# Gated cross-attention blocks with ternary feed-forward, latent attention and routed experts

A Trainium2 kernel in Tile, and a series of changes to it. Each change is traced through the code, then its result is given.

The kernel keeps all eight batches of `x` in `x_sb` and updates them in place through four passes over the batches: `xattn0`, a ternary feed-forward `ffn0`, `xattn1`, and a last loop with latent attention and experts. TensorE does the products and transposes into PSUM tags `mm`, `sc`, `pt` and `av`; VectorE and ScalarE move the results to SBUF, apply softmax, norms and activations, and add the gated results to `x_sb`. Weights go through sixteen 8 KiB slots of tag `w`, activations through seven 4 KiB slots of `t4` and six 2 KiB slots of `h2`, and row statistics through the tags of `small`. `in_turn` issues the first stage of head or expert `i` before the second stage of `i - 1`. Semaphores are generated from the tile accesses, and a slot passes to a new tile only when every access of the old one is done.

## The inputs

The reference program's inputs, by name, type and shape:

~~~text
x: float32 [8, 256, 512]
ctx_2048: float32 [8, 256, 512]
g_xattn: float32 [2]
g_ffn: float32 [2]
L0_xattn_q_w: float32 [512, 512]
L0_xattn_q_b: float32 [512]
L0_xattn_k_w: float32 [512, 512]
L0_xattn_k_b: float32 [512]
L0_xattn_v_w: float32 [512, 512]
L0_xattn_v_b: float32 [512]
L0_xattn_k_img_w: float32 [512, 512]
L0_xattn_k_img_b: float32 [512]
L0_xattn_v_img_w: float32 [512, 512]
L0_xattn_v_img_b: float32 [512]
L0_xattn_o_w: float32 [512, 512]
L0_xattn_o_b: float32 [512]
L0_xattn_norm_q_w: float32 [512]
L0_xattn_norm_k_w: float32 [512]
L0_xattn_norm_k_img_w: float32 [512]
L0_ffn_w_gate: float32 [2048, 512]
L0_ffn_w_up: float32 [2048, 512]
L0_ffn_w_down: float32 [512, 2048]
L0_ffn_ln_weight: float32 [2048]
L1_xattn_Wq: float32 [512, 2048]
L1_xattn_Wk: float32 [512, 2048]
L1_xattn_Wv: float32 [512, 2048]
L1_xattn_Wo: float32 [2048, 512]
L1_ffn_ln1_w: float32 [512]
L1_ffn_ln2_w: float32 [512]
L1_ffn_kv_d_w: float32 [512, 128]
L1_ffn_q_d_w: float32 [512, 128]
L1_ffn_k_u_w: float32 [128, 256]
L1_ffn_v_u_w: float32 [128, 512]
L1_ffn_q_u_w: float32 [128, 256]
L1_ffn_rope_k_w: float32 [512, 256]
L1_ffn_rope_q_w: float32 [128, 256]
L1_ffn_o_w: float32 [512, 512]
L1_ffn_sh_gate: float32 [512, 256]
L1_ffn_sh_up: float32 [512, 256]
L1_ffn_sh_down: float32 [256, 512]
L1_ffn_r_gate: float32 [7, 512, 256]
L1_ffn_r_up: float32 [7, 512, 256]
L1_ffn_r_down: float32 [7, 256, 512]
L1_ffn_router_w: float32 [512, 7]
L1_ffn_router_b: float32 [7]
~~~

## The kernel

This version passes the check below.

~~~python
import math
from contextlib import ExitStack
import concourse.bass as bass
import concourse.tile as tile
from concourse import mybir
from concourse.masks import make_identity
from concourse._compat import with_exitstack
F32 = mybir.dt.float32
BF16 = mybir.dt.bfloat16
AF = mybir.ActivationFunctionType
ALU = mybir.AluOpType
AX = mybir.AxisListType
P = 128
B, S, D = 8, 256, 512
ND = D // P
NT = S // P
NH = 16
FF = 2048
NE = 8
MAGIC = 12582912.0
MASKED = -1.0e30
@with_exitstack
def flamingo_kernel(ctx: ExitStack, tc: tile.TileContext, a: dict, out: bass.AP):
    nc = tc.nc
    const = ctx.enter_context(tc.tile_pool(name="const", bufs=1))
    xpool = ctx.enter_context(tc.tile_pool(name="x", bufs=1))
    wpool = ctx.enter_context(tc.tile_pool(name="w", bufs=16))
    tpool = ctx.enter_context(tc.tile_pool(name="t4", bufs=7))
    hpool = ctx.enter_context(tc.tile_pool(name="h2", bufs=6))
    small = ctx.enter_context(tc.tile_pool(name="small", bufs=2))
    psum = ctx.enter_context(tc.tile_pool(name="ps", bufs=2, space=bass.MemoryType.PSUM))
    def unit(shape, name, dtype=F32):
        return wpool.tile(shape, dtype, tag="w", name=name)
    def t4(shape, name, dtype=F32):
        return tpool.tile(shape, dtype, tag="t4", name=name)
    def h2(shape, name, dtype=F32):
        return hpool.tile(shape, dtype, tag="h2", name=name)
    def sm(shape, tag, bufs=2):
        return small.tile(shape, F32, tag=tag, name=tag, bufs=bufs)
    def ps(tag, shape, name, dtype=F32):
        bufs = 1 if tag == "av" else 2
        return psum.tile(shape, dtype, tag=tag, name=name, bufs=bufs)
    ident = const.tile([P, P], F32, tag="ident", name="ident")
    make_identity(nc, ident)
    identb = const.tile([P, P], BF16, tag="identb", name="identb")
    nc.vector.tensor_copy(identb, ident)
    ones = const.tile([P, P], F32, tag="ones", name="ones")
    nc.vector.memset(ones, 1.0)
    maskf = h2([P, P], "maskf")
    nc.gpsimd.memset(maskf, 0.0)
    nc.gpsimd.affine_select(
        out=maskf, in_=maskf, pattern=[[-1, P]], base=0, channel_multiplier=1,
        compare_op=ALU.is_ge, fill=MASKED,
    )
    maskb = const.tile([P, P], BF16, tag="maskb", name="maskb")
    nc.vector.tensor_copy(maskb, maskf)
    def fixed(value, tag):
        t = const.tile([P, 1], F32, tag=tag, name=tag)
        nc.vector.memset(t, value)
        return t
    eps5 = fixed(1e-5, "eps5")
    eps6 = fixed(1e-6, "eps6")
    nmagic = fixed(-MAGIC, "nmagic")
    x_sb = xpool.tile([P, B * NT, D], F32, tag="x", name="x_sb")
    def load_x(b):
        nc.gpsimd.dma_start(
            out=x_sb[:, b * NT : (b + 1) * NT, :], in_=a["x"][b].rearrange("(t p) d -> p t d", p=P)
        )
    def load_ctx(b, name):
        t = t4([P, ND, S], f"ctxT_{name}{b}")
        nc.gpsimd.dma_start(out=t, in_=a["ctxT"][b])
        return t
    def load_unit(src, shape, name):
        t = unit(shape, name)
        nc.sync.dma_start(out=t, in_=src)
        return t
    gates = const.tile([P, 4], F32, tag="gates", name="gates")
    nc.gpsimd.dma_start(out=gates[:, 0:2], in_=a["g_xattn"].partition_broadcast(P))
    nc.gpsimd.dma_start(out=gates[:, 2:4], in_=a["g_ffn"].partition_broadcast(P))
    tg = const.tile([P, 4], F32, tag="tg", name="tg")
    nc.scalar.activation(tg, gates, AF.Tanh)
    tg_x0, tg_x1, tg_f0, tg_f1 = (tg[:, i : i + 1] for i in range(4))
    load_x(0)
    def inv_sqrt(src, n, tag, eps, scale=1.0):
        r = sm([P, n], tag)
        nc.scalar.activation(r, src, AF.Sqrt, bias=eps, scale=scale)
        ri = sm([P, n], tag + "i")
        nc.vector.reciprocal(ri, r)
        return ri
    def layernorm(b, name):
        stats = sm([P, NT, 6], "bnst")
        mv = sm([P, NT, 2], "bnmv")
        for t in range(NT):
            nc.vector.bn_stats(stats[:, t, :], x_sb[:, b * NT + t, :])
            nc.vector.bn_aggr(mv[:, t, :], stats[:, t, :])
        r = inv_sqrt(mv[:, :, 1], NT, "lnr", eps5)
        xn = t4([P, NT, D], f"xn_{name}{b}")
        for t in range(NT):
            nc.vector.tensor_scalar(
                xn[:, t, :], x_sb[:, b * NT + t, :], mv[:, t, 0:1], r[:, t : t + 1],
                ALU.subtract, ALU.mult,
            )
        return xn
    def transposed(src, name):
        dst = t4([P, ND, S], name)
        for cp in range(ND // 2):
            pt = ps("pt", [P, 2, S], f"{name}_p{cp}")
            for c in range(2):
                for t in range(NT):
                    lo = (2 * cp + c) * P
                    nc.tensor.transpose(pt[:, c, t * P : (t + 1) * P], src[:, t, lo : lo + P], ident)
            if cp % 2 == 0:
                nc.vector.tensor_copy(dst[:, 2 * cp : 2 * cp + 2, :], pt)
            else:
                nc.scalar.copy(dst[:, 2 * cp : 2 * cp + 2, :], pt)
        return dst
    def linear(xT, w, t, name, tag="mm"):
        p = ps(tag, [P, D], name)
        for c in range(ND):
            nc.tensor.matmul(
                p, lhsT=xT[:, c, t * P : (t + 1) * P], rhs=w[:, c, :], start=(c == 0), stop=(c == ND - 1)
            )
        return p
    def sums_of_squares(src, name):
        ss = sm([P, NT], "ss")
        for t in range(NT):
            junk = h2([P, D], f"sq_{name}{t}")
            nc.scalar.activation(junk, src[:, t, :], AF.Square, accum_out=ss[:, t : t + 1])
        return ss
    def softmax(sc, widths, name):
        nm = sm([P, NT], "nm", 4)
        su = sm([P, NT], "su", 4)
        rs = sm([P, NT], "rs", 4)
        if len(set(widths)) == 1:
            nc.vector.tensor_reduce(nm, sc, AX.X, ALU.max, negate=True)
        else:
            for t, n in enumerate(widths):
                nc.vector.tensor_reduce(nm[:, t : t + 1], sc[:, t, :n], AX.X, ALU.max, negate=True)
        pr = h2([P, NT, S], name)
        for t, n in enumerate(widths):
            nc.scalar.activation(
                pr[:, t, :n], sc[:, t, :n], AF.Exp, bias=nm[:, t : t + 1], accum_out=su[:, t : t + 1]
            )
        nc.vector.reciprocal(rs, su)
        for t, n in enumerate(widths):
            nc.vector.tensor_scalar(pr[:, t, :n], pr[:, t, :n], rs[:, t : t + 1], None, ALU.mult)
        return pr
    def probs_transposed(pr, on_scalar, name):
        pt = ps("pt", [P, NT, S], f"{name}_p")
        for kc in range(NT):
            for t in range(NT):
                nc.tensor.transpose(
                    pt[:, kc, t * P : (t + 1) * P], pr[:, t, kc * P : (kc + 1) * P], ident
                )
        pT = h2([P, NT, S], name)
        if on_scalar:
            nc.scalar.copy(pT, pt)
        else:
            nc.vector.tensor_copy(pT, pt)
        return pT
    def in_turn(n, first, second):
        held = None
        for i in range(n):
            new = first(i)
            if held is not None:
                second(i - 1, held)
            held = new
        second(n - 1, held)
    wq0, wk0, wv0, wo0 = (
        load_unit(a[n], [P, ND, D], n) for n in ("L0_q_w", "L0_k_img_w", "L0_v_img_w", "L0_o_w")
    )
    rows1 = unit([P, 4, D], "rows1")
    rows2 = unit([P, 4, D], "rows2")
    bias_of = {}
    for i, n in enumerate(("q_b", "k_img_b", "v_img_b", "o_b", "norm_q_w", "norm_k_img_w")):
        row = (rows1 if i < 4 else rows2)[:, i % 4, :]
        nc.sync.dma_start(out=row, in_=a["L0_" + n].partition_broadcast(P))
        bias_of[n] = row
    head_scale0 = 1.0 / math.sqrt(32.0)
    tern = {n: [] for n in ("gate", "up", "down")}
    wscale = {}
    def load_tern(n):
        return [load_unit(a["L0_w_" + n][i], [P, FF], f"w_{n}{i}") for i in range(4)]
    def tern_mean(n, staged):
        sums = sm([P, 4], "wsum")
        for i, t in enumerate(staged):
            nc.vector.tensor_reduce(sums[:, i : i + 1], t, AX.X, ALU.add, apply_absolute_value=True)
        total = sm([P, 1], "wtot")
        nc.vector.tensor_reduce(total, sums, AX.X, ALU.add)
        p = ps("mm", [P, 1], f"wmean_{n}")
        nc.tensor.matmul(p, lhsT=ones, rhs=total, start=True, stop=True)
        step = const.tile([P, 1], F32, tag=f"step_{n}", name=f"step_{n}")
        nc.vector.tensor_scalar(step, p, 1.0 / (D * FF), 1e-5, ALU.mult, ALU.max)
        inv = const.tile([P, 1], F32, tag=f"inv_{n}", name=f"inv_{n}")
        nc.vector.reciprocal(inv, step)
        wscale[n] = step
        return inv
    def tern_quantize(n, staged, inv):
        for i, t in enumerate(staged):
            if i % 2 == 0:
                tern[n].append(unit([P, 2, FF], f"tern_{n}{i // 2}", BF16))
            nc.vector.tensor_scalar(t, t, inv, 1.0, ALU.mult, ALU.min)
            nc.vector.tensor_scalar(t, t, -1.0, MAGIC, ALU.max, ALU.add)
            nc.scalar.activation(tern[n][-1][:, i % 2, :], t, AF.Identity, bias=nmagic)
    def xattn0(b):
        xn = layernorm(b, "A")
        ctxT = load_ctx(b, "A")
        xnT = transposed(xn, f"xnT_A{b}")
        ss = sm([P, 2 * NT], "ssqk")
        toks = []
        for i, (src, w, bias) in enumerate(((xnT, wq0, "q_b"), (ctxT, wk0, "k_img_b"))):
            tok = t4([P, NT, D], f"tok_A{b}_{i}")
            for t in range(NT):
                p = linear(src, w, t, f"lin_A{b}_{i}{t}")
                nc.vector.tensor_tensor(tok[:, t, :], p, bias_of[bias], ALU.add)
                junk = h2([P, D], f"sq_A{b}_{i}{t}")
                j = i * NT + t
                nc.scalar.activation(junk, tok[:, t, :], AF.Square, accum_out=ss[:, j : j + 1])
            toks.append(tok)
        r = inv_sqrt(ss, 2 * NT, "rqk", eps6, 1.0 / D)
        nc.vector.tensor_scalar(r[:, 0:NT], r[:, 0:NT], head_scale0, None, ALU.mult)
        heads = []
        for i, weight in enumerate(("norm_q_w", "norm_k_img_w")):
            for t in range(NT):
                j = i * NT + t
                nc.vector.scalar_tensor_tensor(
                    toks[i][:, t, :], toks[i][:, t, :], r[:, j : j + 1], bias_of[weight], ALU.mult, ALU.mult
                )
            heads.append(transposed(toks[i], f"hT_A{b}_{i}"))
        qT, kT = heads
        v = t4([P, NT, D], f"v_A{b}")
        for t in range(NT):
            p = linear(ctxT, wv0, t, f"v_A{b}_{t}")
            nc.vector.tensor_tensor(v[:, t, :], p, bias_of["v_img_b"], ALU.add)
        av = ps("av", [P, ND, S], f"av_A{b}")
        def scores(h):
            c, j = h // 4, 32 * (h % 4)
            sc = ps("sc", [P, NT, S], f"sc_A{b}_{h}")
            for t in range(NT):
                nc.tensor.matmul(
                    sc[:, t, :], lhsT=qT[j : j + 32, c, t * P : (t + 1) * P], rhs=kT[j : j + 32, c, :],
                    start=True, stop=True,
                )
            return softmax(sc, (S, S), f"pr_A{b}_{h}")
        def values(h, pr):
            c, j = h // 4, 32 * (h % 4)
            pT = probs_transposed(pr, h % 2 == 0, f"pT_A{b}_{h}")
            for kc in range(NT):
                nc.tensor.matmul(
                    av[j : j + 32, c, :], lhsT=v[:, kc, h * 32 : h * 32 + 32], rhs=pT[:, kc, :],
                    start=(kc == 0), stop=(kc == NT - 1),
                )
        in_turn(NH, scores, values)
        oT = t4([P, ND, S], f"oT_A{b}")
        nc.scalar.copy(oT[:, 0:2, :], av[:, 0:2, :])
        nc.vector.tensor_copy(oT[:, 2:4, :], av[:, 2:4, :])
        for t in range(NT):
            p = linear(oT, wo0, t, f"o_A{b}_{t}")
            y = h2([P, D], f"y_A{b}_{t}")
            nc.vector.tensor_tensor(y, p, bias_of["o_b"], ALU.add)
            xt = x_sb[:, b * NT + t, :]
            nc.vector.scalar_tensor_tensor(xt, y, tg_x0, xt, ALU.mult, ALU.add)
    staged = {}
    inverse = {}
    for b in range(B):
        if b + 1 < B:
            load_x(b + 1)
        n = ("gate", "up", "down")[min(b // 2, 2)]
        if b < 6:
            if b % 2 == 0:
                staged[n] = load_tern(n)
            else:
                inverse[n] = tern_mean(n, staged[n])
        xattn0(b)
        if b < 6 and b % 2 == 1:
            tern_quantize(n, staged.pop(n), inverse[n])
    lnw = load_unit(a["L0_ln_weight"].partition_broadcast(P), [P, FF], "lnw")
    order1 = [(n, g) for g in range(4) for n in ("Wq", "Wk", "Wv", "Wo")]
    w1 = {}
    def load_w1(keys):
        for n, g in keys:
            w1[n, g] = load_unit(a["L1_" + n][g], [P, 4, D], f"{n}{g}")
    load_w1(order1[:5])
    def quantized(src, n, tag):
        step = sm([P, NT], tag + "d")
        inv = sm([P, NT], tag + "s")
        nc.vector.tensor_scalar(step, src, 1e-5, None, ALU.max)
        nc.vector.reciprocal(inv, step)
        nc.vector.tensor_scalar(inv, inv, 127.0, None, ALU.mult)
        nc.vector.tensor_scalar(step, step, 1.0 / 127.0, None, ALU.mult)
        return step, inv
    def ffn0(b):
        xn = layernorm(b, "B")
        amax = sm([P, NT], "amax1")
        nc.vector.tensor_reduce(amax, xn, AX.X, ALU.max, apply_absolute_value=True)
        step, inv = quantized(amax, D, "q1")
        sg_scale = sm([P, NT], "sgs")
        up_scale = sm([P, NT], "ups")
        nc.vector.tensor_scalar(sg_scale, step, wscale["gate"], None, ALU.mult)
        nc.vector.tensor_scalar(up_scale, step, wscale["up"], None, ALU.mult)
        hs = []
        ss = sm([P, NT], "ssB")
        for t in range(NT):
            nc.vector.tensor_scalar(xn[:, t, :], xn[:, t, :], inv[:, t : t + 1], MAGIC, ALU.mult, ALU.add)
            qi = h2([P, D], f"qi_{b}{t}", BF16)
            nc.scalar.activation(qi, xn[:, t, :], AF.Identity, bias=nmagic)
            pt = ps("pt", [P, ND, P], f"qiT_p{b}{t}", BF16)
            for c in range(ND):
                nc.tensor.transpose(pt[:, c, :], qi[:, c * P : (c + 1) * P], identb)
            qT = h2([P, ND, P], f"qiT_{b}{t}", BF16)
            nc.vector.tensor_scalar(qT, pt, 127.0, -128.0, ALU.min, ALU.max)
            h = unit([P, 4, D], f"h_{b}{t}")
            for ic in range(4):
                pg = ps("mm", [P, D], f"g_{b}{t}{ic}")
                pu = ps("sc", [P, D], f"u_{b}{t}{ic}")
                for p, n in ((pg, "gate"), (pu, "up")):
                    for c in range(ND):
                        nc.tensor.matmul(
                            p, lhsT=qT[:, c, :], rhs=tern[n][c // 2][:, c % 2, ic * D : (ic + 1) * D],
                            start=(c == 0), stop=(c == ND - 1),
                        )
                sg = h2([P, D], f"sg_{b}{t}{ic}")
                nc.scalar.activation(sg, pg, AF.Silu, scale=sg_scale[:, t : t + 1])
                nc.vector.scalar_tensor_tensor(
                    h[:, ic, :], pu, up_scale[:, t : t + 1], sg, ALU.mult, ALU.mult
                )
            sq = t4([P, FF], f"sq_{b}{t}", BF16)
            hf = h.rearrange("p c d -> p (c d)")
            nc.scalar.activation(sq, hf, AF.Square, accum_out=ss[:, t : t + 1])
            hs.append(hf)
        r = inv_sqrt(ss, NT, "rB", eps6, 1.0 / FF)
        amax = sm([P, NT], "amax2")
        for t in range(NT):
            nc.vector.scalar_tensor_tensor(hs[t], hs[t], r[:, t : t + 1], lnw, ALU.mult, ALU.mult)
            nc.vector.tensor_reduce(amax[:, t : t + 1], hs[t], AX.X, ALU.max, apply_absolute_value=True)
        step, inv = quantized(amax, FF, "q2")
        coef = sm([P, NT], "coefB")
        nc.vector.tensor_scalar(coef, step, wscale["down"], tg_f0, ALU.mult, ALU.mult)
        pd = ps("av", [P, NT, D], f"d_{b}")
        for t in range(NT):
            nc.vector.tensor_scalar(hs[t], hs[t], inv[:, t : t + 1], MAGIC, ALU.mult, ALU.add)
            qi = t4([P, FF], f"qh_{b}{t}", BF16)
            nc.scalar.activation(qi, hs[t], AF.Identity, bias=nmagic)
            hT = t4([P, FF // P, P], f"qhT_{b}{t}", BF16)
            for g in range(2):
                pt = ps("pt", [P, 8, P], f"qhT_p{b}{t}{g}", BF16)
                for c in range(8):
                    lo = (8 * g + c) * P
                    nc.tensor.transpose(pt[:, c, :], qi[:, lo : lo + P], identb)
                nc.vector.tensor_scalar(hT[:, 8 * g : 8 * g + 8, :], pt, 127.0, -128.0, ALU.min, ALU.max)
            for c in range(FF // P):
                w = tern["down"][c // 8].rearrange("p a (b d) -> p (a b) d", d=D)
                nc.tensor.matmul(
                    pd[:, t, :], lhsT=hT[:, c, :], rhs=w[:, c % 8, :],
                    start=(c == 0), stop=(c == FF // P - 1),
                )
            xt = x_sb[:, b * NT + t, :]
            nc.vector.scalar_tensor_tensor(xt, pd[:, t, :], coef[:, t : t + 1], xt, ALU.mult, ALU.add)
    for b in range(B):
        ffn0(b)
    load_w1(order1[5:])
    head_scale1 = 1.0 / math.sqrt(128.0)
    def xattn1(b):
        xn = layernorm(b, "C")
        ctxT = load_ctx(b, "C")
        xnT = transposed(xn, f"xnT_C{b}")
        acc = ps("av", [P, NT, D], f"acc_{b}")
        v_of = {}
        def scores(h):
            g, lo = h // 4, (h % 4) * P
            if h % 4 == 0:
                v = t4([P, NT, D], f"v_C{b}_{g}")
                for t in range(NT):
                    p = linear(ctxT, w1["Wv", g], t, f"v_C{b}_{g}{t}")
                    if t == 0:
                        nc.scalar.copy(v[:, t, :], p)
                    else:
                        nc.vector.tensor_copy(v[:, t, :], p)
                v_of[g] = v
            p = ps("mm", [P, 2, S], f"qk_C{b}_{h}")
            for i, (n, src) in enumerate((("Wq", xnT), ("Wk", ctxT))):
                for c in range(ND):
                    nc.tensor.matmul(
                        p[:, i, :], lhsT=w1[n, g][:, c, lo : lo + P], rhs=src[:, c, :],
                        start=(c == 0), stop=(c == ND - 1),
                    )
            qk = h2([P, 2, S], f"qk_{b}_{h}")
            nc.scalar.activation(qk[:, 0, :], p[:, 0, :], AF.Copy, scale=head_scale1)
            nc.vector.tensor_copy(qk[:, 1, :], p[:, 1, :])
            sc = ps("sc", [P, NT, S], f"sc_C{b}_{h}")
            for t in range(NT):
                nc.tensor.matmul(
                    sc[:, t, :], lhsT=qk[:, 0, t * P : (t + 1) * P], rhs=qk[:, 1, :], start=True, stop=True
                )
            return softmax(sc, (S, S), f"pr_C{b}_{h}")
        def values(h, pr):
            g, lo = h // 4, (h % 4) * P
            pT = probs_transposed(pr, h % 2 == 0, f"pT_C{b}_{h}")
            p = ps("mm", [P, S], f"o_C{b}_{h}")
            for kc in range(NT):
                nc.tensor.matmul(
                    p, lhsT=v_of[g][:, kc, lo : lo + P], rhs=pT[:, kc, :], start=(kc == 0), stop=(kc == NT - 1)
                )
            oT = h2([P, S], f"oT_C{b}_{h}")
            nc.scalar.copy(oT, p)
            for t in range(NT):
                nc.tensor.matmul(
                    acc[:, t, :], lhsT=oT[:, t * P : (t + 1) * P], rhs=w1["Wo", g][:, h % 4, :],
                    start=(h == 0), stop=(h == NH - 1),
                )
        in_turn(NH, scores, values)
        for t in range(NT):
            xt = x_sb[:, b * NT + t, :]
            nc.vector.scalar_tensor_tensor(xt, acc[:, t, :], tg_x1, xt, ALU.mult, ALU.add)
    for b in range(B):
        xattn1(b)
    lat = unit([P, 4, D], "lat")
    for i, n in enumerate(("kv_d", "q_d", "q_ur", "k_u")):
        nc.sync.dma_start(out=lat[:, i, :], in_=a["L1_" + n])
    kv_d = lat[:, 0, :].rearrange("p (c l) -> p c l", l=P)
    q_d = lat[:, 1, :].rearrange("p (c l) -> p c l", l=P)
    q_ur, k_u = lat[:, 2, :], lat[:, 3, :]
    rope_k = load_unit(a["L1_rope_k"], [P, ND, D], "rope_k")
    rest = unit([P, 4, D], "rest")
    nc.sync.dma_start(out=rest[:, 0, :], in_=a["L1_v_u"])
    nc.sync.dma_start(out=rest[:, 1, :], in_=a["L1_ln1"].partition_broadcast(P))
    nc.sync.dma_start(out=rest[:, 2, :], in_=a["L1_ln2"].partition_broadcast(P))
    NR = NE - 1
    nc.sync.dma_start(out=rest[:, 3, 0 : ND * NR], in_=a["L1_router_w"])
    nc.sync.dma_start(out=rest[:, 3, ND * NR : ND * NR + NR], in_=a["L1_router_b"].partition_broadcast(P))
    nc.sync.dma_start(out=rest[:, 3, D - P : D], in_=a["rot"])
    rot = rest[:, 3, D - P : D]
    v_u, ln1, ln2 = (rest[:, i, :] for i in range(3))
    router_w = rest[:, 3, 0 : ND * NR].rearrange("p (c e) -> p c e", e=NR)
    router_b = rest[:, 3, ND * NR : ND * NR + NR]
    wo1 = load_unit(a["L1_o_w"], [P, ND, D], "wo1")
    rope_sb = const.tile([P, 2, S], F32, tag="rope", name="rope_sb")
    nc.gpsimd.dma_start(out=rope_sb, in_=a["rope"])
    cos2, sin2 = (rope_sb[:, i : i + 1, :].to_broadcast([P, 2, S]) for i in range(2))
    e_gu, e_d = [], []
    for e in range(NE):
        e_gu.append(load_unit(a["L1_e_gu"][e], [P, 2, ND, S], f"e_gu{e}"))
        if e % 2 == 0:
            two = load_unit(a["L1_e_d"][e // 2], [P, 2, 2, D], f"e_d{e}")
        e_d.append(two[:, e % 2, :, :])
    falling = const.tile([P, NR], F32, tag="falling", name="falling")
    for e in range(NR):
        nc.vector.memset(falling[:, e : e + 1], float(NR - e))
    tg8 = const.tile([P, 1], F32, tag="tg8", name="tg8")
    nc.vector.tensor_scalar(tg8, tg_f1, 1.0 / 8.0, None, ALU.mult)
    def rmsnorm(src, weight, name):
        ss = sums_of_squares(src, name)
        r = inv_sqrt(ss, NT, "rD", eps5, 1.0 / D)
        dst = t4([P, NT, D], name)
        for t in range(NT):
            nc.vector.scalar_tensor_tensor(
                dst[:, t, :], src[:, t, :], r[:, t : t + 1], weight, ALU.mult, ALU.mult
            )
        return dst
    def latent_attention(b, xl):
        xT = transposed(rmsnorm(xl, ln1, f"x1_{b}"), f"x1T_{b}")
        p = ps("mm", [P, 2, S], f"lat_{b}")
        for i, w in enumerate((kv_d, q_d)):
            for c in range(ND):
                nc.tensor.matmul(p[:, i, :], lhsT=w[:, c, :], rhs=xT[:, c, :], start=(c == 0), stop=(c == ND - 1))
        latT = h2([P, 2, S], f"latT_{b}")
        nc.scalar.copy(latT, p)
        heads = []
        for i in range(2):
            dst = t4([P, ND, S], f"hT_D{b}_{i}")
            for cp in range(ND // 2):
                p = ps("mm", [P, 2, S], f"pre_p{b}_{i}{cp}")
                for k in range(2):
                    lo = (2 * cp + k) * P
                    if i == 0:
                        nc.tensor.matmul(
                            p[:, k, :], lhsT=q_ur[:, lo : lo + P], rhs=latT[:, 1, :], start=True, stop=True
                        )
                    else:
                        nc.tensor.matmul(
                            p[:, k, :], lhsT=k_u[:, lo : lo + P], rhs=latT[:, 0, :], start=True, stop=False
                        )
                        for c in range(ND):
                            nc.tensor.matmul(
                                p[:, k, :], lhsT=rope_k[:, c, lo : lo + P], rhs=xT[:, c, :],
                                start=False, stop=(c == ND - 1),
                            )
                pre = h2([P, 2, S], f"pre_{b}_{i}{cp}")
                nc.scalar.activation(pre, p, AF.Copy, scale=head_scale0 if i == 0 else 1.0)
                pr = ps("sc", [P, 2, S], f"rot_p{b}_{i}{cp}")
                nc.tensor.matmul(
                    pr.rearrange("p k s -> p (k s)"), lhsT=rot, rhs=pre.rearrange("p k s -> p (k s)"),
                    start=True, stop=True,
                )
                turned = h2([P, 2, S], f"turned_{b}_{i}{cp}")
                nc.vector.tensor_tensor(turned, pr, sin2, ALU.mult)
                d = dst[:, 2 * cp : 2 * cp + 2, :]
                nc.gpsimd.tensor_tensor(d, pre, cos2, ALU.mult)
                nc.vector.tensor_tensor(d, d, turned, ALU.add)
            heads.append(dst)
        qT, kT = heads
        v = t4([P, NT, D], f"v_D{b}")
        for t in range(NT):
            p = ps("mm", [P, D], f"v_D{b}_{t}")
            nc.tensor.matmul(p, lhsT=latT[:, 0, t * P : (t + 1) * P], rhs=v_u, start=True, stop=True)
            nc.scalar.copy(v[:, t, :], p)
        av = ps("av", [P, ND, S], f"av_D{b}")
        def scores(h):
            c, j = h // 4, 32 * (h % 4)
            sc = ps("sc", [P, NT, S], f"sc_D{b}_{h}")
            for t in range(NT):
                n = (t + 1) * P
                nc.tensor.matmul(
                    sc[:, t, :n], lhsT=qT[j : j + 32, c, t * P : (t + 1) * P], rhs=kT[j : j + 32, c, :n],
                    start=True, stop=False,
                )
                nc.tensor.matmul(sc[:, t, n - P : n], lhsT=identb, rhs=maskb, start=False, stop=True)
            return softmax(sc, (P, S), f"pr_D{b}_{h}")
        def values(h, pr):
            c, j = h // 4, 32 * (h % 4)
            pt = ps("pt", [P, 3, P], f"pT_p{b}_{h}")
            for i, (t, kc) in enumerate(((0, 0), (1, 0), (1, 1))):
                nc.tensor.transpose(pt[:, i, :], pr[:, t, kc * P : (kc + 1) * P], ident)
            pT = h2([P, 3 * P], f"pT_D{b}_{h}")
            if h % 2 == 0:
                nc.scalar.copy(pT, pt.rearrange("p i q -> p (i q)"))
            else:
                nc.vector.tensor_copy(pT, pt.rearrange("p i q -> p (i q)"))
            lo = h * 32
            nc.tensor.matmul(
                av[j : j + 32, c, :], lhsT=v[:, 0, lo : lo + 32], rhs=pT[:, 0:S], start=True, stop=False
            )
            nc.tensor.matmul(
                av[j : j + 32, c, P:S], lhsT=v[:, 1, lo : lo + 32], rhs=pT[:, S : 3 * P], start=False, stop=True
            )
        in_turn(NH, scores, values)
        oT = t4([P, ND, S], f"oT_D{b}")
        nc.scalar.copy(oT[:, 0:2, :], av[:, 0:2, :])
        nc.vector.tensor_copy(oT[:, 2:4, :], av[:, 2:4, :])
        for t in range(NT):
            p = linear(oT, wo1, t, f"o_D{b}_{t}")
            nc.vector.tensor_tensor(xl[:, t, :], xl[:, t, :], p, ALU.add)
    def route(b, hT):
        bc = [P, NT, NR]
        prob = sm(bc, "prob")
        p = ps("mm", bc, f"logits_{b}")
        for t in range(NT):
            for c in range(ND):
                nc.tensor.matmul(
                    p[:, t, :], lhsT=hT[:, c, t * P : (t + 1) * P], rhs=router_w[:, c, :],
                    start=(c == 0), stop=(c == ND - 1),
                )
        nc.vector.tensor_tensor(prob, p, router_b.unsqueeze(1).to_broadcast(bc), ALU.add)
        nc.scalar.activation(prob, prob, AF.Sigmoid)
        rank = falling.unsqueeze(1).to_broadcast(bc)
        left, tops, chosen = prob, [], []
        for k in range(2):
            top = sm([P, NT], f"top{k}")
            nc.vector.tensor_reduce(top, left, AX.X, ALU.max)
            hit = sm(bc, f"hit{k}")
            nc.vector.tensor_tensor(hit, left, top.unsqueeze(2).to_broadcast(bc), ALU.is_equal)
            nc.vector.tensor_tensor(hit, hit, rank, ALU.mult)
            first = sm([P, NT], f"first{k}")
            nc.vector.tensor_reduce(first, hit, AX.X, ALU.max)
            one = sm(bc, f"one{k}")
            nc.vector.tensor_tensor(one, hit, first.unsqueeze(2).to_broadcast(bc), ALU.is_equal)
            tops.append(top)
            chosen.append(one)
            if k == 0:
                left = sm(bc, "left")
                nc.vector.scalar_tensor_tensor(left, one, -4.0, prob, ALU.mult, ALU.add)
        total = sm([P, NT], "topsum")
        nc.vector.tensor_tensor(total, tops[0], tops[1], ALU.add)
        inv = sm([P, NT], "topinv")
        nc.vector.reciprocal(inv, total)
        nc.vector.tensor_tensor(chosen[0], chosen[0], chosen[1], ALU.add)
        nc.vector.tensor_tensor(chosen[0], chosen[0], prob, ALU.mult)
        coef = sm([P, NT, NE], "coef")
        for t in range(NT):
            nc.vector.tensor_scalar(
                coef[:, t, 0:NR], chosen[0][:, t, :], inv[:, t : t + 1], tg8, ALU.mult, ALU.mult
            )
            nc.vector.tensor_copy(coef[:, t, NR:NE], tg8)
        return coef
    def experts(b, hT, coef):
        def inner(e):
            act = h2([P, 2, S], f"act_{b}_{e}")
            for ic in range(2):
                p = ps("mm" if ic == 0 else "sc", [P, 2, S], f"gu_{b}_{e}{ic}")
                for i in range(2):
                    for c in range(ND):
                        nc.tensor.matmul(
                            p[:, i, :], lhsT=e_gu[e][:, i, c, ic * P : (ic + 1) * P], rhs=hT[:, c, :],
                            start=(c == 0), stop=(c == ND - 1),
                        )
                sg = h2([P, S], f"sg_D{b}_{e}{ic}")
                nc.scalar.activation(sg, p[:, 0, :], AF.Silu)
                nc.vector.tensor_tensor(act[:, ic, :], sg, p[:, 1, :], ALU.mult)
            return act
        def outer(e, act):
            p = ps("av", [P, NT, D], f"down_{b}_{e}")
            for t in range(NT):
                for ic in range(2):
                    nc.tensor.matmul(
                        p[:, t, :], lhsT=act[:, ic, t * P : (t + 1) * P], rhs=e_d[e][:, ic, :],
                        start=(ic == 0), stop=(ic == 1),
                    )
            for t in range(NT):
                xt = x_sb[:, b * NT + t, :]
                nc.vector.scalar_tensor_tensor(xt, p[:, t, :], coef[:, t, e : e + 1], xt, ALU.mult, ALU.add)
        in_turn(NE, inner, outer)
    for b in range(B):
        xl = layernorm(b, "D")
        latent_attention(b, xl)
        for t in range(NT):
            xt = x_sb[:, b * NT + t, :]
            nc.vector.scalar_tensor_tensor(xt, xl[:, t, :], tg_f1, xt, ALU.mult, ALU.add)
        hT = transposed(rmsnorm(xl, ln2, f"x2_{b}"), f"x2T_{b}")
        coef = route(b, hT)
        experts(b, hT, coef)
        nc.gpsimd.dma_start(
            out=out[b].rearrange("(t p) d -> p t d", p=P), in_=x_sb[:, b * NT : (b + 1) * NT, :]
        )
def _rope_constants():
    import numpy as np
    rd = 16
    inv_freq = (np.float32(1.0) / np.power(np.float32(10000.0), np.arange(0, rd, 2, dtype=np.float32) / np.float32(rd))).astype(np.float32)
    ang = np.outer(np.arange(S, dtype=np.float32), inv_freq).astype(np.float32)
    ang = np.concatenate([ang, ang], axis=1).T.astype(np.float64)
    table = np.zeros((P, 2, S), np.float32)
    table[:, 0, :] = 1.0
    rot = np.zeros((P, P), np.float32)
    for head in range(P // 32):
        lo = 32 * head + rd
        table[lo : lo + rd, 0] = np.cos(ang)
        table[lo : lo + rd, 1] = np.sin(ang)
        for i in range(rd // 2):
            rot[lo + rd // 2 + i, lo + i] = -1.0
            rot[lo + i, lo + rd // 2 + i] = 1.0
    return table, rot
def _laid_out(i):
    import numpy as np
    g = {k: np.asarray(v) for k, v in i.items()}
    def rows(w):
        return w.reshape(-1, P, w.shape[1]).transpose(1, 0, 2)
    def by_head(plain, rotary):
        n = plain.shape[0]
        return np.concatenate([plain.reshape(n, NH, 16), rotary.reshape(n, NH, 16)], axis=2).reshape(n, 2 * 16 * NH)
    a = {"x": g["x"], "g_xattn": g["g_xattn"], "g_ffn": g["g_ffn"]}
    a["ctxT"] = g["ctx_2048"].reshape(B, S, ND, P).transpose(0, 3, 2, 1)
    for n in ("q_w", "k_img_w", "v_img_w", "o_w"):
        a["L0_" + n] = rows(g["L0_xattn_" + n].T)
    for n in ("q_b", "k_img_b", "v_img_b", "o_b", "norm_q_w", "norm_k_img_w"):
        a["L0_" + n] = g["L0_xattn_" + n]
    for n in ("gate", "up"):
        a["L0_w_" + n] = g["L0_ffn_w_" + n].T.reshape(4, P, FF)
    a["L0_w_down"] = g["L0_ffn_w_down"].T.reshape(4, 4, P, D).transpose(0, 2, 1, 3).reshape(4, P, FF)
    a["L0_ln_weight"] = g["L0_ffn_ln_weight"]
    for n in ("Wq", "Wk", "Wv"):
        a["L1_" + n] = g["L1_xattn_" + n].reshape(ND, P, 4, D).transpose(2, 1, 0, 3)
    a["L1_Wo"] = g["L1_xattn_Wo"].reshape(4, 4, P, D).transpose(0, 2, 1, 3)
    m = {k[len("L1_ffn_") :]: v for k, v in g.items() if k.startswith("L1_ffn_")}
    a["L1_kv_d"] = rows(m["kv_d_w"]).reshape(P, D)
    a["L1_q_d"] = rows(m["q_d_w"]).reshape(P, D)
    a["L1_q_ur"] = by_head(m["q_u_w"], m["rope_q_w"])
    a["L1_k_u"] = by_head(m["k_u_w"], np.zeros_like(m["k_u_w"]))
    a["L1_rope_k"] = rows(by_head(np.zeros_like(m["rope_k_w"]), m["rope_k_w"]))
    a["L1_v_u"] = m["v_u_w"]
    a["L1_o_w"] = rows(m["o_w"])
    a["L1_ln1"], a["L1_ln2"] = m["ln1_w"], m["ln2_w"]
    a["L1_router_w"] = rows(m["router_w"]).reshape(P, -1)
    a["L1_router_b"] = m["router_b"]
    gate = np.concatenate([m["r_gate"], m["sh_gate"][None]])
    up = np.concatenate([m["r_up"], m["sh_up"][None]])
    down = np.concatenate([m["r_down"], m["sh_down"][None]])
    gu = np.stack([gate, up], axis=1).reshape(NE, 2, ND, P, S)
    a["L1_e_gu"] = gu.transpose(0, 3, 1, 2, 4)
    a["L1_e_d"] = down.reshape(NE // 2, 2, 2, P, D).transpose(0, 3, 1, 2, 4)
    a["rope"], a["rot"] = _rope_constants()
    return {k: np.ascontiguousarray(v) for k, v in a.items()}
def kernel(**inputs):
    import concourse.bacc as _bacc
    import concourse.tile as _tile
    from concourse.bass_utils import run_bass_kernel_spmd as _run
    nc = _bacc.Bacc("TRN2", target_bir_lowering=False, num_devices=1)
    arrays, aps = {}, {}
    for name, v in _laid_out(inputs).items():
        arrays[f"in_{name}_dram"] = v
        aps[name] = nc.dram_tensor(
            f"in_{name}_dram", v.shape, mybir.dt.from_np(v.dtype), kind="ExternalInput"
        ).ap()
    out = nc.dram_tensor("out_0_dram", (B, S, D), F32, kind="ExternalOutput").ap()
    with _tile.TileContext(nc) as tc:
        flamingo_kernel(tc, aps, out)
    r = _run(nc, [arrays], core_ids=[0])
    return r.results[0]["out_0_dram"]
~~~

## The check

Each version is built for the chip and then run in the instruction-level simulator with its race detector on. The run must end, and the outputs must be finite and agree with the reference within bounds. A version can fail by a data race (a PSUM bank conflict among them), a semaphore race, a deadlock, NaN or inf, wrong values, a read of memory that it has not written, or a refusal by the build. The simulator fills memory that was never written with NaN and refuses most reads of bytes that still belong to an earlier tile. Tile gives a tile its slot at its first write; tiles of one tag take their slots in the order in which the code first writes them, while other ready work may be reordered; a deadlock over slots is found when the kernel is built.

## Change 1, to the kernel above

~~~diff
--- before.py
+++ after.py
@@ -280,7 +280,7 @@
     def load_w1(keys):
         for n, g in keys:
             w1[n, g] = load_unit(a["L1_" + n][g], [P, 4, D], f"{n}{g}")
-    load_w1(order1[:5])
+    load_w1(order1[:7])
     def quantized(src, n, tag):
         step = sm([P, NT], tag + "d")
         inv = sm([P, NT], tag + "s")
@@ -324,7 +324,7 @@
                 nc.vector.scalar_tensor_tensor(
                     h[:, ic, :], pu, up_scale[:, t : t + 1], sg, ALU.mult, ALU.mult
                 )
-            sq = t4([P, FF], f"sq_{b}{t}", BF16)
+            sq = unit([P, FF], f"sq_{b}{t}")
             hf = h.rearrange("p c d -> p (c d)")
             nc.scalar.activation(sq, hf, AF.Square, accum_out=ss[:, t : t + 1])
             hs.append(hf)
@@ -358,7 +358,7 @@
             nc.vector.scalar_tensor_tensor(xt, pd[:, t, :], coef[:, t : t + 1], xt, ALU.mult, ALU.add)
     for b in range(B):
         ffn0(b)
-    load_w1(order1[5:])
+    load_w1(order1[7:])
     head_scale1 = 1.0 / math.sqrt(128.0)
     def xattn1(b):
         xn = layernorm(b, "C")
~~~

The change loads seven instead of five `w1` tiles before the `ffn0` loop and moves the squares' scratch tile `sq` from the BF16 `t4` tag to an F32 tile of the `w` tag. Two things are to be checked: whether the sixteen `w` slots cover every tile live together in `ffn0`, and whether `ss` still receives each row's sum of squares before `inv_sqrt` reads it.

Entering `ffn0(0)`, tag `w` holds six ternary tiles (two each for gate, up and down), `lnw`, and seven `w1` tiles: 14 of 16. In the `t` loop `h` is first written before `sq`. For `t` = 0 they take slots 15 and 16. That `sq` is only the output of the Square activation and has no reader, so its slot returns and `h` of `t` = 1 takes it. All 16 are now held, and `sq` of `t` = 1 asks for a seventeenth.

`ss` gets column 0 from the Square of `t` = 0 and column 1 from the Square of `t` = 1, the very activation that waits for the slot. `inv_sqrt(ss, NT, "rB", eps6, 1.0 / FF)` reads both columns. Both `h` tiles stay until `hs[t]` is scaled by its result `r` and requantized. The ternary tiles and `lnw` stay for all eight batches, and the `w1` tiles stay for `xattn1`, which reads the `x_sb` rows that `ffn0` updates. Square waits for a slot, each holder waits for Square, and the circle is closed.

Verdict: it deadlocks.

Result: the version deadlocked.

~~~text
DeadlockException: Deadlock detected!
Tile bnmv_4882 (needed by I-4884, InstBNStatsAggregate from kernel.py::95) is waiting for a slot of tag 'bnmv' (without tag= or offset=, a tile's tag is its name) of pool 'small' (bufs=2); all of that tag's slots are held by bnmv_4370, bnmv_4626.
Tile bnst_5393 (needed by I-5395, InstBNStats from kernel.py::94) is waiting for a slot of tag 'bnst' (without tag= or offset=, a tile's tag is its name) of pool 'small' (bufs=2); all of that tag's slots are held by bnst_4881, bnst_5137.
[cut]
~~~

## Change 2, to the kernel above

~~~diff
--- before.py
+++ after.py
@@ -35,8 +35,8 @@
         return tpool.tile(shape, dtype, tag="t4", name=name)
     def h2(shape, name, dtype=F32):
         return hpool.tile(shape, dtype, tag="h2", name=name)
-    def sm(shape, tag, bufs=2):
-        return small.tile(shape, F32, tag=tag, name=tag, bufs=bufs)
+    def sm(shape, tag):
+        return small.tile(shape, F32, tag=tag, name=tag)
     def ps(tag, shape, name, dtype=F32):
         bufs = 1 if tag == "av" else 2
         return psum.tile(shape, dtype, tag=tag, name=name, bufs=bufs)
@@ -128,9 +128,9 @@
             nc.scalar.activation(junk, src[:, t, :], AF.Square, accum_out=ss[:, t : t + 1])
         return ss
     def softmax(sc, widths, name):
-        nm = sm([P, NT], "nm", 4)
-        su = sm([P, NT], "su", 4)
-        rs = sm([P, NT], "rs", 4)
+        nm = sm([P, NT], "nm")
+        su = sm([P, NT], "su")
+        rs = sm([P, NT], "rs")
         if len(set(widths)) == 1:
             nc.vector.tensor_reduce(nm, sc, AX.X, ALU.max, negate=True)
         else:
~~~

The change removes the `bufs` argument from `sm`, so that every tag of `small`, including `nm`, `su` and `rs`, takes the pool's own count of two. Two things are to be checked: whether `nm`, `su` and `rs` are each last read before the second later `softmax` call needs their slot, and whether `coef` and the other `sm` tags keep the slots that they had.

`nm` is written by `tensor_reduce` and read as `bias` by the two Exp activations. `su` is filled by their `accum_out` and read by `nc.vector.reciprocal(rs, su)`. `rs` is read by the two closing `tensor_scalar` calls. All of these lines lie inside one `softmax` call; what leaves it is `pr`, an `h2` tile, and `values` reads none of the three. When `in_turn` reaches `scores(h + 2)`, the readers of head `h`'s three tiles already stand two calls earlier in the code. The slot wait of head `h + 2` therefore looks only backwards, and two slots per tag suffice.

The old `sm` had a default of 2, and `small` is opened with `bufs=2`. Every call outside `softmax` passes only a shape and a tag, so those counts stay at two. `coef` of batch `b` is read up to the last `outer` of `experts(b)`, and `route(b + 2)` comes after that. The pool gives up two slots for each of three tags, 6 × 32 = 192 bytes per partition, so it takes less space than it did.

Verdict: it passes the check.

Result: the version passed the check.

## Change 3, to the kernel above

~~~diff
--- before.py
+++ after.py
@@ -158,14 +158,12 @@
         else:
             nc.vector.tensor_copy(pT, pt)
         return pT
-    def in_turn(n, first, second):
-        held = None
-        for i in range(n):
-            new = first(i)
-            if held is not None:
-                second(i - 1, held)
-            held = new
-        second(n - 1, held)
+    def in_turn(n, *stages):
+        held = {}
+        for i in range(n + len(stages) - 1):
+            for k, stage in enumerate(stages):
+                if 0 <= i - k < n:
+                    held[i - k] = stage(i - k, *((held[i - k],) if k else ()))
     wq0, wk0, wv0, wo0 = (
         load_unit(a[n], [P, ND, D], n) for n in ("L0_q_w", "L0_k_img_w", "L0_v_img_w", "L0_o_w")
     )
@@ -242,15 +240,16 @@
                     start=True, stop=True,
                 )
             return softmax(sc, (S, S), f"pr_A{b}_{h}")
-        def values(h, pr):
+        def turned(h, pr):
+            return probs_transposed(pr, h % 2 == 0, f"pT_A{b}_{h}")
+        def values(h, pT):
             c, j = h // 4, 32 * (h % 4)
-            pT = probs_transposed(pr, h % 2 == 0, f"pT_A{b}_{h}")
             for kc in range(NT):
                 nc.tensor.matmul(
                     av[j : j + 32, c, :], lhsT=v[:, kc, h * 32 : h * 32 + 32], rhs=pT[:, kc, :],
                     start=(kc == 0), stop=(kc == NT - 1),
                 )
-        in_turn(NH, scores, values)
+        in_turn(NH, scores, turned, values)
         oT = t4([P, ND, S], f"oT_A{b}")
         nc.scalar.copy(oT[:, 0:2, :], av[:, 0:2, :])
         nc.vector.tensor_copy(oT[:, 2:4, :], av[:, 2:4, :])
@@ -289,7 +288,7 @@
         nc.vector.tensor_scalar(inv, inv, 127.0, None, ALU.mult)
         nc.vector.tensor_scalar(step, step, 1.0 / 127.0, None, ALU.mult)
         return step, inv
-    def ffn0(b):
+    def inner0(b):
         xn = layernorm(b, "B")
         amax = sm([P, NT], "amax1")
         nc.vector.tensor_reduce(amax, xn, AX.X, ALU.max, apply_absolute_value=True)
@@ -328,7 +327,9 @@
             hf = h.rearrange("p c d -> p (c d)")
             nc.scalar.activation(sq, hf, AF.Square, accum_out=ss[:, t : t + 1])
             hs.append(hf)
-        r = inv_sqrt(ss, NT, "rB", eps6, 1.0 / FF)
+        return hs, inv_sqrt(ss, NT, "rB", eps6, 1.0 / FF)
+    def outer0(b, held):
+        hs, r = held
         amax = sm([P, NT], "amax2")
         for t in range(NT):
             nc.vector.scalar_tensor_tensor(hs[t], hs[t], r[:, t : t + 1], lnw, ALU.mult, ALU.mult)
@@ -356,8 +357,7 @@
                 )
             xt = x_sb[:, b * NT + t, :]
             nc.vector.scalar_tensor_tensor(xt, pd[:, t, :], coef[:, t : t + 1], xt, ALU.mult, ALU.add)
-    for b in range(B):
-        ffn0(b)
+    in_turn(B, inner0, outer0)
     load_w1(order1[5:])
     head_scale1 = 1.0 / math.sqrt(128.0)
     def xattn1(b):
@@ -366,7 +366,7 @@
         xnT = transposed(xn, f"xnT_C{b}")
         acc = ps("av", [P, NT, D], f"acc_{b}")
         v_of = {}
-        def scores(h):
+        def heads(h):
             g, lo = h // 4, (h % 4) * P
             if h % 4 == 0:
                 v = t4([P, NT, D], f"v_C{b}_{g}")
@@ -387,15 +387,18 @@
             qk = h2([P, 2, S], f"qk_{b}_{h}")
             nc.scalar.activation(qk[:, 0, :], p[:, 0, :], AF.Copy, scale=head_scale1)
             nc.vector.tensor_copy(qk[:, 1, :], p[:, 1, :])
+            return qk
+        def scores(h, qk):
             sc = ps("sc", [P, NT, S], f"sc_C{b}_{h}")
             for t in range(NT):
                 nc.tensor.matmul(
                     sc[:, t, :], lhsT=qk[:, 0, t * P : (t + 1) * P], rhs=qk[:, 1, :], start=True, stop=True
                 )
             return softmax(sc, (S, S), f"pr_C{b}_{h}")
-        def values(h, pr):
+        def turned(h, pr):
+            return probs_transposed(pr, h % 2 == 0, f"pT_C{b}_{h}")
+        def values(h, pT):
             g, lo = h // 4, (h % 4) * P
-            pT = probs_transposed(pr, h % 2 == 0, f"pT_C{b}_{h}")
             p = ps("mm", [P, S], f"o_C{b}_{h}")
             for kc in range(NT):
                 nc.tensor.matmul(
@@ -403,12 +406,15 @@
                 )
             oT = h2([P, S], f"oT_C{b}_{h}")
             nc.scalar.copy(oT, p)
+            return oT
+        def outputs(h, oT):
+            g = h // 4
             for t in range(NT):
                 nc.tensor.matmul(
                     acc[:, t, :], lhsT=oT[:, t * P : (t + 1) * P], rhs=w1["Wo", g][:, h % 4, :],
                     start=(h == 0), stop=(h == NH - 1),
                 )
-        in_turn(NH, scores, values)
+        in_turn(NH, heads, scores, turned, values, outputs)
         for t in range(NT):
             xt = x_sb[:, b * NT + t, :]
             nc.vector.scalar_tensor_tensor(xt, acc[:, t, :], tg_x1, xt, ALU.mult, ALU.add)
@@ -492,11 +498,11 @@
                     pr.rearrange("p k s -> p (k s)"), lhsT=rot, rhs=pre.rearrange("p k s -> p (k s)"),
                     start=True, stop=True,
                 )
-                turned = h2([P, 2, S], f"turned_{b}_{i}{cp}")
-                nc.vector.tensor_tensor(turned, pr, sin2, ALU.mult)
+                sines = h2([P, 2, S], f"sines_{b}_{i}{cp}")
+                nc.vector.tensor_tensor(sines, pr, sin2, ALU.mult)
                 d = dst[:, 2 * cp : 2 * cp + 2, :]
                 nc.gpsimd.tensor_tensor(d, pre, cos2, ALU.mult)
-                nc.vector.tensor_tensor(d, d, turned, ALU.add)
+                nc.vector.tensor_tensor(d, d, sines, ALU.add)
             heads.append(dst)
         qT, kT = heads
         v = t4([P, NT, D], f"v_D{b}")
@@ -516,8 +522,7 @@
                 )
                 nc.tensor.matmul(sc[:, t, n - P : n], lhsT=identb, rhs=maskb, start=False, stop=True)
             return softmax(sc, (P, S), f"pr_D{b}_{h}")
-        def values(h, pr):
-            c, j = h // 4, 32 * (h % 4)
+        def turned(h, pr):
             pt = ps("pt", [P, 3, P], f"pT_p{b}_{h}")
             for i, (t, kc) in enumerate(((0, 0), (1, 0), (1, 1))):
                 nc.tensor.transpose(pt[:, i, :], pr[:, t, kc * P : (kc + 1) * P], ident)
@@ -526,6 +531,9 @@
                 nc.scalar.copy(pT, pt.rearrange("p i q -> p (i q)"))
             else:
                 nc.vector.tensor_copy(pT, pt.rearrange("p i q -> p (i q)"))
+            return pT
+        def values(h, pT):
+            c, j = h // 4, 32 * (h % 4)
             lo = h * 32
             nc.tensor.matmul(
                 av[j : j + 32, c, :], lhsT=v[:, 0, lo : lo + 32], rhs=pT[:, 0:S], start=True, stop=False
@@ -533,7 +541,7 @@
             nc.tensor.matmul(
                 av[j : j + 32, c, P:S], lhsT=v[:, 1, lo : lo + 32], rhs=pT[:, S : 3 * P], start=False, stop=True
             )
-        in_turn(NH, scores, values)
+        in_turn(NH, scores, turned, values)
         oT = t4([P, ND, S], f"oT_D{b}")
         nc.scalar.copy(oT[:, 0:2, :], av[:, 0:2, :])
         nc.vector.tensor_copy(oT[:, 2:4, :], av[:, 2:4, :])
~~~

The change lets `in_turn` run any number of stages, divides both cross-attentions and the latent attention into more stages, and splits `ffn0` into `inner0` and `outer0`. Two things are to be checked: whether the six `h2` slots cover the `qk`, `pr`, `pT` and `oT` tiles live together in `xattn1`, and whether the sixteen `w` slots cover the `h` tiles of two batches beside the resident weights.

In round `i`, `xattn1` runs `heads(i)`, `scores(i-1)`, `turned(i-2)`, `values(i-3)` and `outputs(i-4)`. Four `h2` tiles cross into a round, one each of `qk`, `pr`, `pT` and `oT`. `heads` writes a new `qk`: five. The score matmuls are the last readers of the old `qk` and come before Exp writes the new `pr`: five. The transposes finish the old `pr` before the new `pT`, and the value matmuls finish the old `pT` before the new `oT`: five each time. Six slots cover that, and each wait looks back in the code.

Tag `w` holds six ternary tiles, `lnw` and five `w1` tiles, which is 12. `in_turn(B, inner0, outer0)` runs `inner0(b+1)` before `outer0(b)`, so two batches hold two `h` tiles each: exactly 16. `inner0(b+2)` follows `outer0(b)`, whose activation into `qi` reads `hs[t]` last. The two `r` tiles held across stages match the two slots of `rBi`, and the two stages touch the `x_sb` rows of different batches.

Verdict: it passes the check.

Result: the version passed the check.

## Change 4, on top of change 3

~~~diff
--- before.py
+++ after.py
@@ -240,16 +240,15 @@
                     start=True, stop=True,
                 )
             return softmax(sc, (S, S), f"pr_A{b}_{h}")
-        def turned(h, pr):
-            return probs_transposed(pr, h % 2 == 0, f"pT_A{b}_{h}")
-        def values(h, pT):
+        def values(h, pr):
             c, j = h // 4, 32 * (h % 4)
+            pT = probs_transposed(pr, h % 2 == 0, f"pT_A{b}_{h}")
             for kc in range(NT):
                 nc.tensor.matmul(
                     av[j : j + 32, c, :], lhsT=v[:, kc, h * 32 : h * 32 + 32], rhs=pT[:, kc, :],
                     start=(kc == 0), stop=(kc == NT - 1),
                 )
-        in_turn(NH, scores, turned, values)
+        in_turn(NH, scores, values)
         oT = t4([P, ND, S], f"oT_A{b}")
         nc.scalar.copy(oT[:, 0:2, :], av[:, 0:2, :])
         nc.vector.tensor_copy(oT[:, 2:4, :], av[:, 2:4, :])
~~~

The change folds `turned` back into `values` in `xattn0`, so that its heads run through `in_turn` in two stages instead of three. Two things are to be checked: whether `in_turn` hands `values` the `pr` of the same head, and whether the `h2` slots cover the `pr` and `pT` tiles live together when `scores` runs one head ahead of `values`.

`in_turn(NH, scores, values)` in `xattn0` now has stages `k` = 0 and `k` = 1. Round `i` stores the `pr` of `scores(i)` in `held[i]`, then calls `values(i - 1, held[i - 1])`. Key `i - 1` was filled by `scores(i - 1)` one round before and has not been assigned since. Round 16 rejects index 16 for `scores` and runs `values(15, held[15])`. Each `values` therefore gets the probabilities of its own head, and `probs_transposed` turns them before the matmuls read `pT`.

In `h2`, Exp first writes `pr` of head `i` while `pr` of head `i - 1` is still to be read: two tiles. The four transposes then read the older `pr` into `pt`, and the copy out of `pt` first writes `pT` of head `i - 1`, making at most three. The two matmuls into `av` read that `pT` in the same round, before the line that writes the next `pr`. Three of six slots are needed, and every release that a first write waits for stands earlier in the code, so no wait can close a circle.

Verdict: it passes the check.

Result: the version passed the check.

## Change 5, to the kernel above

~~~diff
--- before.py
+++ after.py
@@ -26,8 +26,8 @@
     xpool = ctx.enter_context(tc.tile_pool(name="x", bufs=1))
     wpool = ctx.enter_context(tc.tile_pool(name="w", bufs=16))
     tpool = ctx.enter_context(tc.tile_pool(name="t4", bufs=7))
-    hpool = ctx.enter_context(tc.tile_pool(name="h2", bufs=6))
-    small = ctx.enter_context(tc.tile_pool(name="small", bufs=2))
+    hpool = ctx.enter_context(tc.tile_pool(name="h2", bufs=7))
+    small = ctx.enter_context(tc.tile_pool(name="small", bufs=4))
     psum = ctx.enter_context(tc.tile_pool(name="ps", bufs=2, space=bass.MemoryType.PSUM))
     def unit(shape, name, dtype=F32):
         return wpool.tile(shape, dtype, tag="w", name=name)
~~~

The change raises the buffer count of the `h2` pool from six to seven and the default count of the `small` pool from two to four. Two things are to be checked: whether all SBUF pools together fit in a partition's usable bytes, and whether the counts that `sm` passes for its tags keep the space taken by `small` within that total.

Per partition, `x_sb` takes 16 × 512 × 4 bytes = 32 KiB, `w` 16 × 8 = 128 KiB and `t4` 7 × 4 = 28 KiB. `h2` now takes 7 × 2 = 14 KiB, for 202 KiB so far. The Trainium skill's page on SBUF leaves about 208 KiB usable of 224, after the descriptor scratch. `const` holds `ident` and `ones` at 512 bytes, `identb` and `maskb` at 256, `rope_sb` at 2,048 and thirteen narrow tiles padded to 32: 4,000 bytes. About 2 KiB remains for `small`.

Every tile of `small` comes through `sm`, which passes its own `bufs`: 2 by default, 4 for `nm`, `su` and `rs`. The pool's new count of four is therefore used by no tag. There are 40 tags, 32 of them padded to 32 bytes and eight to 64, so two slots each make 3,072 bytes. The extra two slots of the three softmax tags add 192, giving 3,264 bytes, or 3.1875 KiB. That is unchanged, but the seventh `h2` buffer has taken 2 KiB from what is left, and `small`, the last SBUF pool, cannot be placed.

Verdict: the build refuses it.

Result: the version was refused by the build.

~~~text
ValueError: Not enough space for pool "small" with 3.1875 kb per partition, max_allocated=0 in MemoryType.SB. There was 1.9375 kb per partition left
  Pool allocated at kernel.py:30
  line 694, in kernel: flamingo_kernel(tc, aps, out)
~~~

## Change 6, to the kernel above

~~~diff
--- before.py
+++ after.py
@@ -428,14 +428,14 @@
     NR = NE - 1
     nc.sync.dma_start(out=rest[:, 3, 0 : ND * NR], in_=a["L1_router_w"])
     nc.sync.dma_start(out=rest[:, 3, ND * NR : ND * NR + NR], in_=a["L1_router_b"].partition_broadcast(P))
-    nc.sync.dma_start(out=rest[:, 3, D - P : D], in_=a["rot"])
-    rot = rest[:, 3, D - P : D]
     v_u, ln1, ln2 = (rest[:, i, :] for i in range(3))
     router_w = rest[:, 3, 0 : ND * NR].rearrange("p (c e) -> p c e", e=NR)
     router_b = rest[:, 3, ND * NR : ND * NR + NR]
     wo1 = load_unit(a["L1_o_w"], [P, ND, D], "wo1")
     rope_sb = const.tile([P, 2, S], F32, tag="rope", name="rope_sb")
     nc.gpsimd.dma_start(out=rope_sb, in_=a["rope"])
+    rot = const.tile([P, P], F32, tag="rot", name="rot")
+    nc.gpsimd.dma_start(out=rot, in_=a["rot"])
     cos2, sin2 = (rope_sb[:, i : i + 1, :].to_broadcast([P, 2, S]) for i in range(2))
     e_gu, e_d = [], []
     for e in range(NE):
~~~

The change takes `rot` out of the last columns of `rest` and loads it on the gpsimd queue into a `const` tile of its own. Two things are to be checked: whether the `const` pool with the added tile fits beside the other pools in a partition's usable SBUF bytes, and whether every column of `rest` that is read is still written by a load.

Per partition, `x` takes 32 KiB, `w` 128, `t4` 28 and `h2` 12, which is 200 KiB. The Trainium skill's SBUF page gives about 208 KiB usable, so about 8,192 bytes remain. The `const` tiles made 4,000 bytes, and `rot` at 128 × 4 adds 512: 4,512. `small` has 40 tags, eight padded to 64 bytes and the others to 32; with two slots each, and four for `nm`, `su` and `rs`, it takes 3,264. The sum is 7,776 bytes, inside the 8,192.

Planes 0, 1 and 2 of `rest` are loaded whole and read as `v_u`, `ln1` and `ln2`. In plane 3, `ND * NR` = 28 columns receive the router weights and the next seven the router bias. `router_w` and `router_b` read exactly columns 0 to 34. Columns 384 to 511, formerly `rot`, lose both their load and their reader.

The new `rot` has its own tag with one slot. One DMA writes it before `latent_attention` uses it as `lhsT`, and the tracked write-to-read dependency makes that matmul wait for the DMA's completion.

Verdict: it passes the check.

Result: the version passed the check.
